# A change to a kernel

A Trainium2 kernel in raw Bass. Each change is traced through the code before it is run; then its result is given, and at the end why.

## The inputs

The reference program's inputs, by name, type and shape:

~~~text
L0_attn_x: float32 [4, 2048, 256]
L0_attn_Wq: float32 [256, 256]
L0_attn_Wk: float32 [256, 256]
L0_attn_Wv: float32 [256, 256]
L0_attn_Wb: float32 [16, 256]
L0_attn_Wo: float32 [256, 256]
L0_attn_conv_q: float32 [256, 4]
L0_attn_conv_k: float32 [256, 4]
L0_attn_conv_v: float32 [256, 4]
L0_attn_o_norm_w: float32 [16]
L0_ffn_gate_w: float32 [32, 256]
L0_ffn_gate_bias: float32 [32]
L0_ffn_expert_gate: float32 [32, 128, 256]
L0_ffn_expert_up: float32 [32, 128, 256]
L0_ffn_expert_down: float32 [32, 256, 128]
L0_ffn_shared_gate: float32 [256, 256]
L0_ffn_shared_up: float32 [256, 256]
L0_ffn_shared_down: float32 [256, 256]
L1_attn_A_log: float32 [16]
L1_attn_B: float32 [16, 256]
L1_attn_C: float32 [256, 16]
L1_attn_D: float32 [256]
L1_attn_W_delta: float32 [256, 256]
L1_attn_b_delta: float32 [256]
L1_ffn_weight: float32 [256, 256]
L1_ffn_bias: float32 [256]
~~~

## The kernel

This version passes the check below. Parts that the changes do not touch are left out, as marked.

~~~python
import concourse.bass as bass
from concourse import mybir
from contextlib import ExitStack
B, D, H, HD = 4, 256, 16, 16
P = 128
G = D // P
TB = 128
CH = 32
NC = TB // CH
N = B * TB
KC = 4
HIST = KC - 1
E, EG, TOPG, TOPK, SCALING = 32, 4, 2, 8, 2.5
EI = 128
SHARED = 2
NS = 16
# ... lines 17 to 23 stand in the diff
TAKEN = -3.0e38
LOG_EXP = "natural_log_exp_and_others"
TILE_BANKS = {"T": (3,), "GU": (4, 5, 6), "YT": (7,)}
ALONE_BANKS = {"T": (3, 0), "GU": (4, 5, 6, 1), "YT": (7, 2)}
LAG, LEAD = 3, 3
EARLY = 16
class Ring:
    def __init__(self, full, empty):
        self.full, self.empty = full, empty
        self.used, self.place, self.turn = [0] * len(full), {}, {}
    def take(self, name, i, banks):
        turn = self.turn.get(banks, 0)
        bank = banks[turn % len(banks)]
        self.turn[banks] = turn + 1
        self.place[name, i] = bank, self.used[bank]
        self.used[bank] += 1
        return self.place[name, i]
    def filled(self, engine, name, i):
        bank, use = self.place[name, i]
        engine.wait_ge(self.full[bank], use + 1)
        return bank
    def emptied(self, engine, name, i):
        bank, use = self.place[name, i]
        engine.wait_ge(self.empty[bank], use + 1)
class Steps:
    def __init__(self, sem):
        self.sem, self.n = sem, 0
    def did(self, instruction):
        instruction.then_inc(self.sem, 1)
        self.n += 1
    def wait(self, engine, back=0):
        engine.wait_ge(self.sem, self.n - back)
class Share:
    def __init__(self, run, per, of):
        self.run, self.per, self.of, self.at, self.done = run, per, of, 0, 0
    def __call__(self, weight):
        self.at += weight
        want = self.at * self.per // self.of
        self.run(want - self.done)
        self.done = want
def stages(j, NB):
    on = {s: j + ahead for s, ahead in (("A", 2), ("B", 1), ("C", 0), ("P", -1)) if 0 <= j + ahead < NB}
    if "P" in on and on["P"] + 1 in (NB * 11 // 16, NB):
        on["H"] = int(on["P"] + 1 == NB)
    return on
def network_kernel(nc, x, wproj, wo, wdelta, wb_state, wgate, wc_state, wshared, wexp, wquant, sel,
                   ident, heads, mean, drow, brow, gbrow, convw, onorm, alog, bdelta, lower, out):
    T = x.shape[1]
    NB = T // TB
    HALVES = 2
    FIRST = NB * 11 // 16
    NR = 3
    CAP = B * FIRST * TB + TILE
    NTH = [B * TB * blocks * TOPK // TILE + E - 1 for blocks in (FIRST, NB - FIRST)]
    NT = sum(NTH)
    NQ = -(-max(NTH) // P)
    NY = 6
    SPARE = NY * TILE
    ROWS = E * CAP + E * TILE
    xs = [nc.dram_tensor(f"scr_xs{h}", [ROWS, ROW], F32, kind="Internal").ap() for h in range(HALVES)]
    ys = [nc.dram_tensor(f"scr_ys{h}", [SPARE + blocks * B * TB * TOPK, D], F32, kind="Internal").ap()
          for h, blocks in enumerate((FIRST, NB - FIRST))]
    x1s = nc.dram_tensor("scr_x1", [NB, P, NC * D], F32, kind="Internal").ap()
    with ExitStack() as ctx:
        first = ctx.enter_context(ExitStack())
        def sb(name, shape, dt=F32):
            return ctx.enter_context(nc.sbuf_tensor(name, shape, dt))
        def sb1(name, shape, dt=F32):
            return first.enter_context(nc.sbuf_tensor(name, shape, dt))
        def sem(name):
            return ctx.enter_context(nc.semaphore(name))
        identity = sb("identity", [P, P])
        w_quant = sb("w_quant", [P, G, D])
        one_col = sb("one_col", [P, 1])
        zero_col = sb("zero_col", [P, 1])
        eps_col = sb("eps_col", [P, 1])
        eps5_col = sb("eps5_col", [P, 1])
        least_col = sb("least_col", [P, 1])
        less_col = sb("less_col", [P, 1])
        a_neg = sb("a_neg", [P, 1])
        a_log = sb("a_log", [P, 1])
        idx = sb("idx", [P, NR, NC, TOPK], I32)
        row_ids = sb("row_ids", [P, NC, TOPK])
# ... lines 107 to 124 left out
        zeros = sb("zeros", [P, 2 * ROW])
# ... lines 126 to 164 left out
        before = sb1("before", [P, P])
# ... lines 166 to 187 left out
        xn_r = sb1("xn_r", [P, NR, NC, ROW])
        silu_s = sq_o[:, 0:N]
        oh1 = tu[:, 1].rearrange("p i k -> p (i k)").rearrange("p (c k e) -> p c k e", c=NC, k=TOPK)
        first.close()
        NX, NW, NX3, NH, NRT = 6, 7, 4, 5, 18
        SL = (NTH[1] + LAG - 30) // (FIRST - 2)
        xt = sb("xt", [P, NX, 2, ROW])
# ... lines 195 to 199 left out
        hit = sb("hit", [P, 4, TOPK])
        hit_of = sb("hit_of", [P, 4, 2, TOPK])
# ... lines 202 to 208 left out
        yg = sb("yg", [P, NG, TOPK + 1, D])
# ... lines 210 to 287 left out
        s_xt = [sem(f"s_xt{n}") for n in range(NX)]
# ... lines 289 to 311 left out
        SENT = NC * TOPK
# ... lines 313 to 322 left out
        def _(pe):
# ... lines 324 to 435 left out
            def route_turn(p, g):
                pe.wait_ge(s_xn["route"], p + 1)
                turn_rows("RT", p, xn_r[:, p % NR, :, 0:D], g)
# ... lines 439 to 575 left out
            def turn_tile(t):
                pe.wait_ge(s_xt[t % NX], 16 * (t // NX + 1))
                bank = into("T", t)
                for k in range(G):
                    for r in range(2):
                        last = pe.transpose(ps[:, bank, k * TILE + r * P:k * TILE + (r + 1) * P],
                                            xt[:, t % NX, r, k * P:(k + 1) * P], identity[:])
# ... lines 583 to 756 left out
        def _(sp):
# ... lines 758 to 805 left out
            def load_tile(t):
                h, n = (0, t) if t < NTH[0] else (1, t - NTH[0])
                at = sp.value_load(tab[n // P:n // P + 1, h, n % P:n % P + 1], min_val=0, max_val=ROWS - TILE)
                if t >= NX:
                    ring.filled(sp, "T", t - NX)
                    sp.wait_ge(s_route, (t - NX) // 2 + 1)
                sp.dma_start(xt[:, t % NX].rearrange("p r d -> p (r d)"),
                             xs[h][bass.ds(at, TILE), :].rearrange("(p r) d -> p (r d)", r=2))\
                    .then_inc(s_xt[t % NX], 16)
# ... lines 815 to 837 left out
            def load_rows(n):
# ... lines 839 to 849 left out
                at = SPARE + (n - h * NC * FIRST) * P * TOPK
                sp.dma_start(yg[:, n % NG, 0:TOPK, :].rearrange("p k d -> p (k d)"),
                             ys[h][at:at + P * TOPK, :].rearrange("(p k) d -> p (k d)", k=TOPK))\
                    .then_inc(s_yg[n % NG], 16)
                sp.dma_start(yg[:, n % NG, TOPK, :], x1s[i][:, c * D:(c + 1) * D]).then_inc(s_yg[n % NG], 16)
# ... lines 855 to 858 left out
            slots(NTH[0] + 9 + NX)
# ... lines 860 to 883 left out
        def _(pool):
            def send_rows(i, c, k):
                if c == 0 and k == 0:
                    pool.wait_ge(s_idx, i + 1)
                sent = (NC * i + c) * TOPK + k
# ... lines 889 to 891 left out
                nc.gpsimd.indirect_dma_start(
                    xs[int(i >= FIRST)][:, :], bass.IndirectOffsetOnAxis(idx[:, i % NR, c, k:k + 1], 0),
                    xn_r[:, i % NR, c, :], None).then_inc(s_scat[sent % 2], 16)
# ... lines 895 to 904 left out
            EVERY = NTH[0] // (BESIDE * NC * TOPK)
            for i in range(NB - BESIDE):
                for c in range(NC):
                    for k in range(TOPK):
                        send_rows(i, c, k)
            for t in range(NT):
                store_tile(t)
                n = t // EVERY
                if t % EVERY == EVERY - 1 and n < BESIDE * NC * TOPK:
                    send_rows(NB - BESIDE + n // (NC * TOPK), n // TOPK % NC, n % TOPK)
        @block.scalar
        def _(act):
# ... lines 917 to 932 left out
            def route_rows(p):
                if p >= NR:
                    scattered(act, SENT * (p - NR + 1))
                rows("route", p, xn_r[:, p % NR, :, 0:D], x_res[:, p % 2])
# ... lines 937 to 1227 left out
                if i == FIRST - 2:
                    slots(NT)
                if i:
                    store(i - 1)
            quant_turns(NB - 1)
            store(NB - 1)
        @block.vector
        def _(dve):
            V = nc.vector
            sA, sB, sP, sT, s3, sQ, sI = (Steps(s) for s in (s_dA, s_dB, s_dP, s_dT, s_d3, s_dq, s_init))
            sR = Steps(s_dR)
            def norm_stats(src, ph, st):
                for c in range(NC):
                    st.did(V.bn_stats(stats[ph][:, c, :], src[:, c, :]))
                st.wait(dve)
                for c in range(NC):
                    V.bn_aggr(mv[ph][:, c, :], stats[ph][:, c, :]).then_inc(s_var[ph], 1)
            def offsets(ph, i):
                dve.wait_ge(s_std[ph], i + 1)
                V.scalar_tensor_tensor(off[ph][:], mv[ph][:, :, 0], -1.0, std[ph][:], ALU.mult, ALU.mult)\
                    .then_inc(s_off[ph], 1)
            def normalize(dst, src, ph, i, st):
                dve.wait_ge(s_std[ph], i + 1)
                for c in range(NC):
                    last = V.tensor_scalar(dst[:, c, :], src[:, c, :], mv[ph][:, c, 0:1],
                                           std[ph][:, c:c + 1], ALU.subtract, ALU.mult)
                    if c < NC - 1:
                        st.did(last)
                return last
            def quantize(qa, qb, qc, n, st, between=None):
                def blk(t):
                    return t.rearrange("p (n q) -> p n q", q=QB)
                def per_block(k):
                    return qs[:, 0:n, k:k + 1].broadcast_to([P, n, QB])
                st.did(V.tensor_scalar(qb.bitcast(I32), qa.bitcast(I32), 0x7FFFFFFF, None, ALU.bitwise_and))
                st.wait(dve)
                st.did(V.tensor_reduce(qs[:, 0:n, 0], blk(qb), AX.X, ALU.max))
                st.wait(dve)
                if between:
                    between(1)
                st.did(V.tensor_scalar(qs[:, 0:n, 1], qs[:, 0:n, 0], 1.0 / 7.5, 1e-30, ALU.mult, ALU.max))
                st.wait(dve)
                st.did(V.reciprocal(qs[:, 0:n, 2], qs[:, 0:n, 1]))
                st.wait(dve)
                st.did(V.tensor_tensor(blk(qb), blk(qa), per_block(2), ALU.mult))
                st.wait(dve)
                if between:
                    between(1)
                st.did(V.tensor_scalar(qc.bitcast(I32), qb.bitcast(I32), 0x7F800000, None, ALU.bitwise_and))
                st.wait(dve)
                st.did(V.tensor_scalar(qc, qc, 1.0, STEP_MAGIC, ALU.max, ALU.mult))
                st.wait(dve)
                if between:
                    between(1)
                st.did(V.tensor_tensor(qa, qb, qc, ALU.add))
                st.wait(dve)
                st.did(V.tensor_tensor(qa, qa, qc, ALU.subtract))
                st.wait(dve)
                if between:
                    between(1)
                st.did(V.tensor_tensor(qb, qa, qb, ALU.subtract))
                st.wait(dve)
                st.did(V.scalar_tensor_tensor(qb, qb, 16 * STEP_MAGIC, qc, ALU.mult, ALU.is_equal))
                st.wait(dve)
                if between:
                    between(1)
                st.did(V.tensor_tensor(qb, qb, qc, ALU.mult))
                st.wait(dve)
                st.did(V.scalar_tensor_tensor(qa, qb, -1.0 / (8 * STEP_MAGIC), qa, ALU.mult, ALU.add))
                st.wait(dve)
                if between:
                    between(1)
                return V.tensor_tensor(blk(qa), blk(qa), per_block(1), ALU.mult)
            V.memset(zeros[:], 0.0).then_inc(s_init, 1)
            sI.n = 1
            sI.did(V.memset(raw[:, :, :, TB:TB + HIST], 0.0))
            sI.did(V.memset(eps_col[:], 1e-6))
            sI.did(V.memset(eps5_col[:], 1e-5))
            sI.did(V.memset(one_col[:], 1.0))
            sI.did(V.memset(zero_col[:], 0.0))
            sI.did(V.memset(ones_all[:], 1.0))
            sI.did(V.memset(least_col[:], 1e-12))
            sI.did(V.memset(less_col[:], -1e-12))
            sI.did(V.memset(macc[:], 0.0))
            sI.did(V.memset(tab_f[:], 0.0))
            V.memset(s_sb[:], 0.0).then_inc(s_sev, 1)
            dve.wait_ge(s_const, ALL_CONST)
            dve.wait_ge(s_aneg, 1)
            sI.wait(dve)
            sI.did(V.tensor_scalar(a_neg[:], a_neg[:], -1.0, None, ALU.mult))
            for g in range(G):
                sI.did(V.tensor_scalar(w_o[:, g, :], w_o[:, g, :], o_norm[:], None, ALU.mult))
            sI.did(V.tensor_reduce(eye[:], identity[:].rearrange("p (q t) -> p t q", t=CH), AX.X, ALU.add))
            sI.did(V.tensor_reduce(s_mask[:], ones_head[:].rearrange("p (q t) -> p t q", t=2 * HD), AX.X, ALU.add))
            sI.did(V.tensor_tensor_scan(upto[:], ones_all[:], identity[:], zero_col[:], ALU.mult, ALU.add))
            sI.did(V.memset(caps[:], float(CAP)))
            sI.wait(dve)
            sI.did(V.tensor_tensor_scan(m_incl[:], ones_all[:, 0:CH], eye[:], zero_col[:], ALU.mult, ALU.add))
            sI.did(V.tensor_copy(par[:], s_mask[:].rearrange("p (e m) -> p e m", e=2)[:, :, 0]))
            sI.did(V.tensor_tensor(before[:], upto[:], identity[:], ALU.subtract))
            sI.did(V.tensor_reduce(tile_no[:, 0:1], upto[:], AX.X, ALU.add))
            sI.did(V.tensor_tensor_scan(ecap1[:], ones_all[:, 0:E], caps[:], zero_col[:], ALU.mult, ALU.add))
            sI.wait(dve)
            sI.did(V.tensor_tensor(m_strict[:], m_incl[:], eye[:], ALU.subtract))
            sI.did(V.tensor_scalar(tile_no[:, 0:1], tile_no[:, 0:1], -1.0, float(P), ALU.mult, ALU.add))
            sI.did(V.tensor_scalar(ecap1[:], ecap1[:], 1.0 - CAP, None, ALU.add))
            sI.wait(dve)
            for n in range(1, NQ):
                sI.did(V.tensor_scalar(tile_no[:, n:n + 1], tile_no[:, 0:1], float(n * P), None, ALU.add))
            sI.did(V.tensor_scalar(id_base[:], tile_no[:, 0:1], float(TOPK), float(SPARE - 1), ALU.mult, ALU.add))
            for c in range(NC):
                sI.did(V.tensor_tensor_scan(row_ids[:, c, :], ones_all[:, 0:TOPK], ones_all[:, 0:TOPK], zero_col[:],
                                            ALU.mult, ALU.add))
            for r in range(2):
                for n in range(NY):
                    sI.did(V.tensor_scalar(spare[:, n, r:r + 1], tile_no[:, 0:1], 2.0, float(n * TILE + r),
                                           ALU.mult, ALU.add))
                sI.did(V.tensor_scalar(in_tile[:, r:r + 1], tile_no[:, 0:1], 2.0, float(r + 1), ALU.mult, ALU.add))
            sI.wait(dve)
            for c in range(NC):
                sI.did(V.tensor_scalar(row_ids[:, c, :], row_ids[:, c, :], float(c * P * TOPK), None, ALU.add))
            sI.wait(dve)
            flat_ids = row_ids[:].rearrange("p c k -> p (c k)")
            sI.did(V.tensor_tensor(flat_ids, flat_ids, id_base[:].broadcast_to([P, NC * TOPK]), ALU.add))
            sI.wait(dve)
            dve.sem_inc(s_ready, 1)
            def pre_means(i):
                dve.wait_ge(s_x, 64 * (i + 1))
                norm_stats(x_in, "pre", sA)
            def pre_rows(i):
                offsets("pre", i)
            def tap(i, n, k):
                if k == 0:
                    ring.emptied(dve, f"PROJ{n}", i)
                else:
                    tapped[n]()
                dst = conv[:, n, :].rearrange("p (b t) -> p b t", b=B)
                last = V.scalar_tensor_tensor(dst, raw[:, n, :, k:k + TB], conv_w[:, n // G, n % G, k:k + 1], dst,
                                              ALU.mult, ALU.add)
                if k < HIST - 1:
                    sA.did(last)
                    at = sA.n
                    tapped[n] = lambda: dve.wait_ge(s_dA, at)
                else:
                    last.then_inc(s_conv, 1)
            tapped = {}
            def taps(i, *ns):
                for k in range(HIST):
                    for n in ns:
                        tap(i, n, k)
            def query_rows(i):
                dve.wait_ge(s_norm, 2 * (i + 1))
                if i >= 2:
                    dve.wait_ge(s_r, NC * (i - 1))
                sA.did(V.scalar_tensor_tensor(nq[:, i % 2, 1], conv[:, 0:G, :], HD ** -0.5, sq[:, 0:G, :],
                                              ALU.mult, ALU.mult))
            def key_rows(i):
                dve.wait_ge(s_silu, 6 * i + 4)
                V.tensor_tensor(conv[:, G:2 * G, :], conv[:, G:2 * G, :], sq[:, G:2 * G, :], ALU.mult)\
                    .then_inc(s_kn, 1)
                ring.emptied(dve, "PROJ6", i)
                ring.emptied(dve, "PROJ7", i)
                dve.wait_ge(s_kn, i + 1)
                V.scalar_tensor_tensor(nq[:, i % 2, 0], conv[:, G:2 * G, :], -1.0, beta[:], ALU.mult, ALU.mult)\
                    .then_inc(s_nq, 1)
            def new_inputs(i):
# ... lines 1394 to 1539 left out
            def positions(p):
# ... lines 1541 to 1549 left out
                for c in range(NC):
                    st.did(V.max(xn_r[:, p % NR, c, D:D + TOPK], posv[:, c, :]))
            def weights(p):
                st = sP
                pos8, ids, w8 = (xn_r[:, p % NR, :, D + n * TOPK:D + (n + 1) * TOPK] for n in range(3))
                first_id = float((p - (FIRST if p >= FIRST else 0)) * NC * P * TOPK)
                st.wait(dve)
                st.did(V.tensor_scalar(ids, row_ids[:], first_id, None, ALU.add))
                st.did(V.tensor_tensor(oh1, posv[:].unsqueeze(2).broadcast_to([P, NC, TOPK, E]),
                                       pos8.unsqueeze(3).broadcast_to([P, NC, TOPK, E]), ALU.is_equal))
                st.wait(dve)
                st.did(V.tensor_tensor(oh1, oh1, gw[:].unsqueeze(2).broadcast_to([P, NC, TOPK, E]), ALU.mult))
# ... lines 1562 to 1633 left out
                if Ps:
                    head_norm(p)
                if A:
                    pre_means(a)
                if Bs:
                    key_tokens(b_)
                if j >= 2:
                    shared_rows(j - 2, 0)
                if Bs:
                    pair_tiles(b_, 1)
                if j >= 2:
                    shared_rows(j - 2, 1)
                if A:
                    pre_rows(a)
                if Bs:
                    value_tokens(b_)
                if Ps:
                    residual(p)
                if Bs:
                    pair_tiles(b_, 2)
                if C:
                    new_state(j, 0)
                if Ps:
                    route_rows(p)
                    if p:
                        weights(p - 1)
                if Bs:
                    pair_tiles(b_, 3)
                    solve_diagonal()
                    solve(1, 7)
                    solve(7, 11)
                if C:
                    right_side(j, 1)
                if Bs:
                    solve(11, 14)
                if A:
                    taps(a, 2, 3)
                if Bs:
                    solve(14, 16)
                if C:
                    new_state(j, 1)
                if Bs:
                    solve(16, 19)
                if Ps:
                    gated(p, 0)
                if A:
                    taps(a, 0, 1)
                if Bs:
                    solve(19, 22)
                if C:
                    right_side(j, 2)
                if Bs:
                    solve(22, 26)
                if Ps:
                    gated(p, 1)
                if A:
                    taps(a, 4, 5)
                if C:
                    new_state(j, 2)
                if Ps:
                    choose(p)
                if C:
                    right_side(j, 3)
                if Bs:
                    solve(26, 31)
                    solve_back(b_)
                if Ps:
                    positions(p)
                if A:
                    query_rows(a)
                if C:
                    new_state(j, 3)
                if A:
                    key_rows(a)
                    new_inputs(a)
                if "H" in on:
                    tables(on["H"])
            def route_tiles(t):
                st = sR
                for n in (t, t + 1):
# ... lines 1714 to 1720 stand in the diff
                st.wait(dve)
                st.did(V.tensor_tensor(hit_of[:], said[:, :, 1:3, :], hit[:].unsqueeze(2)
                                       .broadcast_to([P, 4, 2, TOPK]), ALU.mult))
                st.wait(dve)
                rows = of_row[:, t % NRT:t % NRT + 2].rearrange("p t r w -> p (t r) w")
                st.did(V.tensor_reduce(rows, hit_of[:], AX.X, ALU.add))
                st.wait(dve)
                V.tensor_tensor(idx_t[:, t % NRT:t % NRT + 2].rearrange("p t r -> p (t r)"), rows[:, :, 0],
                                spare[:, t % NY:t % NY + 2].rearrange("p n r -> p (n r)"), ALU.max)\
                    .then_inc(s_route, 1)
            def tile_step(t):
                dve.wait_ge(s_2s, t + 1)
                bank = ring.place["GU", t][0]
                if t >= NH:
                    ring.filled(dve, "YT", t - NH)
                V.tensor_tensor(h2[:, t % NH, :], sg2[:, t % NH, :], ps[:, bank, TILE:2 * TILE], ALU.mult)\
                    .then_inc(s_xe[bank], 1)
            def slots(n):
                for _ in range(n):
                    t = next(tiles, None)
                    if t is None:
                        return
                    if t < NT:
                        tile_step(t)
                    if t % 2 == 0 and t + 2 < NT:
                        route_tiles(t + 2)
            p = NB - 1
            tiles = iter(range(NT + LAG))
            shared_rows(p - 1, 0)
            shared_rows(p - 1, 1)
            route_tiles(0)
            head_sums(p)
            head_norm(p)
            slots(2)
            residual(p)
            route_rows(p)
            weights(p - 1)
            slots(4)
            gated(p, 0)
            gated(p, 1)
            choose(p)
            slots(4)
            positions(p)
            weights(p)
            shared_rows(p, 0)
            shared_rows(p, 1)
            slots(4)
            tables(1)
            slots(2)
            sP.did(V.memset(h_last[:], 0.0))
            for p in range(NB):
                if p == NB - 1:
                    dve.wait_ge(s_later, ALL_LATER)
                    V.tensor_tensor(d_diag[:], d_diag[:], identity[:].unsqueeze(1).broadcast_to([P, G, P]), ALU.mult)\
                        .then_inc(s_skip, 1)
                    quantize(qa0, qb0, qc0, G * D // QB, sQ, slots).then_inc(s_wqr, 1)
                slots((NTH[0] - EARLY) // NB)
            slots((NTH[0] - EARLY) % NB - 6)
            def combine(i, c):
                n = NC * i + c
                dve.wait_ge(s_yg[n % NG], 32 * (n // NG + 1))
                if c == 0 and i >= NX3:
                    dve.wait_ge(s_store[i % 2], 64 * ((i - NX3) // 2 + 1))
                rows = yg[:, n % NG].rearrange("p k d -> p (k d)")
                k = TOPK
                while k > 2:
                    k //= 2
                    s3.did(V.tensor_tensor(rows[:, 0:k * D], rows[:, 0:k * D], rows[:, k * D:2 * k * D], ALU.add))
                    s3.wait(dve)
                row = x3[:, i % NX3, c, :]
                s3.did(V.tensor_tensor(row, rows[:, 0:D], rows[:, D:2 * D], ALU.add))
                s3.wait(dve)
                V.tensor_tensor(row, row, rows[:, TOPK * D:], ALU.add).then_inc(s_comb, 1)
            def combine_between(i, c, run=slots):
                combine(i, c)
                run(2)
            def tail_means(i):
                dve.wait_ge(s_comb, NC * (i + 1))
                norm_stats(x3[:, i % NX3], "tail", s3)
            def tail_rows(i):
# ... lines 1801 to 1927 left out
~~~

## The check

Each version is built for the chip and then run in the instruction-level simulator with its race detector on. The run must end, and the outputs must be finite and agree with the reference within bounds. A version can fail by a data race, a semaphore race, a deadlock, NaN or inf, wrong values, a read of memory that it has not written, or a refusal by the build. The simulator fills memory that was never written with NaN and refuses most reads of bytes that still belong to an earlier tile. The race detector takes semaphore waits and drains, with what follows from them, as order. Queue order serves between TensorE's matmuls and transposes, except in the row-tile case below; on another engine it does not order a compute instruction's write after an earlier compute instruction's read, whatever the distance. It also counts as data races, when nothing orders them, two engines on one PSUM bank and 32-partition quadrant, reads included; two matmuls from different row tiles of one tiling mode into one bank and quadrant; and two Pool instructions in which different Q7 cores both read or both write the same 16 partitions, the cores being counted from each operand's start partition. A wait on an engine's compute instruction covers its earlier compute instructions. Most reads of SBUF or PSUM bytes last written under another tensor's name are refused, padding included.

## Change 1, to the kernel above

~~~diff
--- before.py
+++ after.py
@@ -17,7 +17,7 @@
 QB = 32
 TILE = 256
 EW = 2 * G * EI + D
-ROW = D + 3 * TOPK
+ROW = 320
 F32, I32 = mybir.dt.float32, mybir.dt.int32
 ALU, ACT, AX = mybir.AluOpType, mybir.ActivationFunctionType, mybir.AxisListType
 STEP_MAGIC = 1.5 * 2.0 ** 20
@@ -1714,7 +1714,7 @@
                     dve.wait_ge(s_xt[n % NX], 16 * (n // NX + 1))
                     if n >= NRT:
                         dve.wait_ge(s_ys[n % NY], 32 * ((n - NRT) // NY + 1))
-                said = xt[:, t % NX:t % NX + 2, :, D:ROW].rearrange("p t r (w k) -> p (t r) w k", w=3)
+                said = xt[:, t % NX:t % NX + 2, :, D:D + 3 * TOPK].rearrange("p t r (w k) -> p (t r) w k", w=3)
                 here = place[:, t:t + 2].rearrange("p t r -> p (t r)")
                 st.did(V.tensor_tensor(hit[:], said[:, :, 0, :], here.unsqueeze(2).broadcast_to([P, 4, TOPK]),
                                        ALU.is_equal))
~~~

### Trace

1. Hunk one changes `ROW` from `D + 3 * TOPK` = 280 to 320. It widens `zeros` [P, 2*ROW], `xn_r` [P, 3, 4, ROW], `xt` [P, 6, 2, ROW] and the DRAM tensors `scr_xs0` and `scr_xs1` [ROWS, ROW]. Hunk two changes the `said` slice of `xt` from `D:ROW` to `D:D + 3 * TOPK`, that is 256:280. No semaphore, PSUM bank or ring changes.

2. Space: `xn_r` grows by 3·4·40·4 = 1920 bytes per partition, `xt` by 6·2·40·4 = 1920, `zeros` by 2·40·4 = 320. `xn_r` belongs to `first`, which is closed before `xt` is allocated, so the two growths are not simply added: each phase grows by 2240 bytes. The Trainium skill's SBUF page gives about 208 KiB usable per partition. Most allocations are left out, so no total can be formed; a refusal for space remains possible but unshown.

3. Does `said` still split? Width 24 with `w=3` gives k = 8. For t = 0 the slots are 0:2 and the view is [P, 4, 3, 8]; for t = 6 the slots are again 0:2, and t = 4 takes 4:6. `hit` is [P, 4, 8] and `hit_of` [P, 4, 2, 8], so the operands match. With the old slice the width would be 64, which 3 does not divide, so hunk two answers exactly that. The (t r) merge also holds: r steps 320 and t steps 640 = 2·320.

4. `turn_tile` reads `xt[:, t % NX, r, k * P:(k + 1) * P]`, columns 0:128 and 128:256. The extra columns do not enter a matmul, and the PSUM shapes stay.

5. Does `load_tile` remain consistent? The destination per partition is 2·320 = 640 elements, 2560 bytes. The source is 256 rows regrouped as (p r), two adjacent rows of 320, also 640. `at` stays at most ROWS − TILE in row units. `xt` and `xs` agree, and the wait counts 16 per load are unaffected.

6. Who writes each column of `xn_r` before it is sent? `route_rows(p)` writes `xn_r[:, p % NR, :, 0:D]`, columns 0:256. `positions(p)` writes `D:D + TOPK`, 256:264. In `weights(p)`, the three views `D + n * TOPK:D + (n + 1) * TOPK` cover 256:264, 264:272 and 272:280. With ROW = 280 these fill the row exactly. With ROW = 320, columns 280:320 have no writer among them.

7. Does an initial memset reach those columns? The vector start-up block is printed: it writes `zeros`, `raw`, the constant columns, `ones_all`, `macc`, `tab_f`, `s_sb`, and later `caps` and others. None names `xn_r`. Some other engines' lines are left out, but the earlier row had no gap that called for such a write.

8. Who reads them? `send_rows` issues `indirect_dma_start(xs[...], ..., xn_r[:, i % NR, c, :], None)`, the whole 320-element row. First trip i = 0, c = 0, k = 0: slot 0, source 1280 bytes per partition, of which the last 160 were never written. A middle trip i = 4 uses slot 1 and sends the same gap. The last block uses slot (NB − 1) % 3, again with no writer for 280:320. The pool waits on `s_idx` and reuse waits order the written columns; they cannot supply bytes nobody wrote.

9. Is the gap harmless because `said` and the transposes skip it? Arithmetic never uses it, so wrong outputs do not follow. But the check faults the read itself: memory never written holds NaN, and bytes last written under another tensor's name are refused, padding included. The scatter is such a read on its first trip. If it were let through, the unwritten values would enter `xs` and `load_tile` would carry them to `xt`, still outside the used columns.

10. `zeros` is filled whole by `V.memset(zeros[:], 0.0)`, so its widened part is written. It covers only rows it is copied to, and it does not reach the source `xn_r` read by the scatter.

11. Races: shapes widen uniformly inside the same slots, no wait moves, and the narrower `said` read lies within the bytes covered by `s_xt`. No new conflict follows within these tensors' own slots.

12. Weighing: the space question is open but without evidence; the unwritten 280:320 of `xn_r` is read by the first scatter on every schedule. The forecast is a refused read of unwritten memory at the first `send_rows`, ahead of any numeric effect.

Verdict before the run: it reads memory that it has not written, or goes out of bounds (chance of passing: 13 in 100).

### Result

The version read memory that it had not written, or went out of bounds.

~~~text
RuntimeError: Attempt to read data for sbuf tensor xn_r (id: 103) accessed memory that's partially uninitialized
~~~

## Trying a fix

Step 8 already names the fault: the first `send_rows` reads whole 320-element rows of `xn_r`, the tensor named with id 103, while writers cover only columns 0:280. The 40 unwritten columns make it partially uninitialized. A start-up fill of all slots is needed.

~~~diff
--- before.py
+++ after.py
@@ -1311,4 +1311,5 @@
             sI.did(V.memset(macc[:], 0.0))
             sI.did(V.memset(tab_f[:], 0.0))
+            sI.did(V.memset(xn_r[:, :, :, D + 3 * TOPK:ROW], 0.0))
             V.memset(s_sb[:], 0.0).then_inc(s_sev, 1)
             dve.wait_ge(s_const, ALL_CONST)
~~~

The fill writes columns 280:320 in all three slots, and no printed line writes them afterwards. It precedes the vector work behind the first send, and `s_init` stays counted by `sI.n`. Remaining risks are a left-out wait on a fixed `s_init` count, and the 1920-byte growth of `xt` pushing a later tensor onto `xn_r` while the last blocks are still sent. Neither is shown, so passing is more likely. Chance of passing: 72 in 100.

The patched version passed the check.

The run confirms that the fill suffices and that neither doubt of the forecast, a fixed `s_init` count or a tensor pushed onto `xn_r`, stopped the check; both rested on left-out lines. The patch, which was not run on a chip, gives the padding defined bytes for one more start-up write and keeps `ROW = 320`. It only quiets the check: the printed code computes the same from columns 0:280 with or without it. Sending only the first 280 columns would not do by itself: the tails of the sent rows in `xs` would then be unwritten, and `load_tile` reads whole rows.

## Why change 1 failed

The rule that decides the case is the stated check's, here for a DMA's source: no read of memory that was never written, even where no arithmetic uses the bytes. Before the change `ROW` was `D + 3 * TOPK`, so the normalized row and the three eight-wide fields filled each row, and the whole-row send needed no fill of its own.

On a chip (not run) stray padding would travel through `xs` into `xt`. `turn_tile` reads columns up to 256 and `said` reads 256:280, so the printed code never computes with it. Only the checker objects.

The trace in hindsight. The trace's forecast rested on the right cause, and steps 6 and 8 decided it. Recounted, the growth of 1920 bytes in `xn_r` and in `xt`, the 1280-byte source, the 160-byte gap and slot 1 for i = 4 hold. Step 7 inferred from the old full row that no unseen engine fills the gap, and the message supports it. Step 10 described the use of `zeros` on left-out lines, of which the message says nothing. The space doubt in step 2 is settled: the run reached a simulated read, and the patched version passed with the same sizes.

To carry over. When a row constant is widened for padding, list the column ranges each writer covers and compare them with every whole-row transfer, since a DMA reads the padding even if no arithmetic does.
